# A change to a kernel

A Trainium2 kernel in Tile for eight cores. Each change is traced through the code before it is run; then its result is given, and at the end why.

## The inputs

From the reference program:

~~~python
kernel_name = 'mk_xattn_seq_d2_seqx_r2_433d2f'
~~~

The reference program's inputs, by name, type and shape, before any split over the cores:

~~~text
x: bfloat16 [4, 1024, 512]
ctx_1024: bfloat16 [4, 1024, 512]
L0_xattn_Wq1: bfloat16 [16, 512, 32]
L0_xattn_Wk1: bfloat16 [16, 512, 32]
L0_xattn_Wv1: bfloat16 [16, 512, 32]
L0_xattn_Wq2: bfloat16 [16, 512, 32]
L0_xattn_Wk2: bfloat16 [16, 512, 32]
L0_xattn_Wv2: bfloat16 [16, 512, 32]
L0_xattn_ln1_g: bfloat16 [512]
L0_xattn_ln1_b: bfloat16 [512]
L0_xattn_ln2_g: bfloat16 [512]
L0_xattn_ln2_b: bfloat16 [512]
L0_xattn_ln3_g: bfloat16 [512]
L0_xattn_ln3_b: bfloat16 [512]
L0_xattn_fc1_w: bfloat16 [512, 512]
L0_xattn_fc1_b: bfloat16 [512]
L0_xattn_fc2_w: bfloat16 [512, 512]
L0_xattn_fc2_b: bfloat16 [512]
~~~

## The kernel

This version passes the check below. Parts that the changes do not touch are left out, as marked.

~~~python
import numpy as np
import ml_dtypes
import concourse.bass as bass
import concourse.tile as tile
from concourse import mybir
from concourse.masks import make_identity
from concourse.libnrt import PhysicalAddress, get_dma_mask_from_physical, logical_to_physical_core_id
from concourse.kernels.custom_comms.operand import DstId, remote_transfer
BF = mybir.dt.bfloat16
F32 = mybir.dt.float32
ALU = mybir.AluOpType
ACTF = mybir.ActivationFunctionType
AX = mybir.AxisListType
H, D, DK, S, B = 16, 512, 32, 1024, 4
EPS = 1e-5
NPT = 17
PVLAG = 8
GROUPS = [list(range(8))]
SCALE = 1.0 / np.sqrt(32.0)
SAFE_LO, SAFE_HI = 1e-25, 1e30
def input_shard_spec():
    four = (("core_a", "core_b"), None, None)
    return {"x": four, "ctx_1024": four}
def _consts():
    p = np.arange(128)
    a = p % 64
    i = np.arange(64)
    diag = np.zeros((2, 128, 2, 64), np.float32)
    tidx = np.zeros((2, 128, 8), np.float32)
    tq = np.zeros((2, 128, 2, 4), np.float32)
    tkey = np.zeros((3, S), np.float32)
    for c in range(2):
        off = np.where(p < 64, c, 1 - c)
        tidx[c] = 128 * np.arange(8)[None, :] + 2 * a[:, None] + off[:, None]
        for qs in range(2):
            qoff = c if qs == 0 else 1 - c
            diag[c, :, qs] = (2 * a + off)[:, None] <= (2 * i + qoff)[None, :]
            tq[c, :, qs] = 256 * np.arange(4)[None, :] + 2 * p[:, None] + qoff
        tkey[c] = tidx[c].T.reshape(-1)
    tidx2 = np.zeros((128, 8), np.float32)
    for cp in range(2):
        for m in range(4):
            tidx2[:, cp * 4 + m] = 256 * m + 2 * p + cp
    tkey[2] = tidx2.T.reshape(-1)
    return diag.astype(ml_dtypes.bfloat16), tidx, tidx2, tkey, tq
def kernel(tc, ins, outs):
    nc = tc.nc
    x, ctx = ins["x"], ins["ctx_1024"]
    W = {k: ins["L0_xattn_" + k] for k in (
# ... lines 50 to 53 left out
    par = nc.snap(pid % 2)
# ... lines 55 to 57 left out
    diag_d = nc.inline_tensor(diag_np, name="diagc")
# ... lines 59 to 63 left out
    PE, ACT, DVE, POOL = (mybir.EngineType.PE, mybir.EngineType.Activation,
                          mybir.EngineType.DVE, mybir.EngineType.Pool)
    with ExitStack() as es:
        cp = es.enter_context(tc.tile_pool(name="const", bufs=1))
        big = es.enter_context(tc.tile_pool(name="big", bufs=1))
        stg = es.enter_context(tc.tile_pool(name="stg", bufs=3))
        ptp = es.enter_context(tc.tile_pool(name="pt", bufs=NPT))
        wk = es.enter_context(tc.tile_pool(name="wk", bufs=2))
        sm = es.enter_context(tc.tile_pool(name="sm", bufs=3))
        psp = es.enter_context(tc.tile_pool(name="ps", bufs=1, space=bass.MemoryType.PSUM))
        es.enter_context(tc.manual_schedule(engines={PE, ACT, DVE, POOL}))
        def bank(b, shape, dtype=F32):
            two = int(np.prod(shape[1:])) * (2 if dtype == BF else 4) > 2048
            return psp.tile(shape, dtype, name="bk%d%s" % (b, "w" if two else ""), offset=2048 * b)
        def pair_exchange(moves):
            dsts = [d for d, _ in moves]
            with tc.collective(replica_groups=GROUPS, shared_outs=dsts, sems=2) as cc:
                passed = cc.remote_sem_update_broadcast(cc.sems[1]).ins
                n = 0
                for arm in tc.SwitchCoreId([POOL], n=128):
                    to = logical_to_physical_core_id(arm.logical ^ 1, arm.node_id_4, trn_type="TRN2")
                    mask = get_dma_mask_from_physical(arm.pa.phys, to)
                    pa = PhysicalAddress.from_phys(to)
                    n = len(moves) * bin(mask).count("1")
                    for d, s in moves:
                        cc.remote_dma_fused([remote_transfer(
                            dst_ids=[DstId(rid=pa.rid, pnc=pa.pnc)], dma_engine_mask=mask,
                            remote_sem=cc.sems[0].sem, src=s, dst=d)])
                cc.wait_inc(cc.sems[0], n, acquire=dsts)
                cc.wait_inc(cc.sems[1], passed.remote_sem_inc(), acquire=dsts)
        x_sb = big.tile([128, 8, D], BF, name="x_sb", tag="A")
# ... lines 95 to 98 left out
        def load_half(name, eng, pool, dst=None, which=None):
            t = pool.tile([128, 8, 4, DK], BF, name="wst" if pool is stg else "w_" + name) if dst is None else dst
            wv = W[name].rearrange("(c h) (p j) k -> c p h (j k)", c=2, p=128)
            eng.dma_start(out=t[:].rearrange("p h j k -> p h (j k)") if dst is None else t,
                          in_=wv[bass.ds(par if which is None else which, 1)].squeeze(0))
            return t
        def relayout(dst, src, eng=None):
            (eng or nc.vector).tensor_copy(dst.rearrange("p j (h k) -> p h j k", k=DK), src)
        wk1n = load_half("Wk1", nc.sync, stg)
        wq1n = load_half("Wq1", nc.scalar, stg)
        wv1 = load_half("Wv1", nc.sync, big)
        x0T = cp.tile([128, 4], BF, name="x0T")
        nc.scalar.dma_start(out=x0T[:], in_=x[0, 0].rearrange("(p j) -> p j", p=128))
        diag = cp.tile([128, 2, 64], BF, name="diag")
        nc.scalar.dma_start(out=diag[:], in_=diag_d[bass.ds(par, 1)].squeeze(0))
        tidx = cp.tile([128, 8], F32, name="tidx")
        nc.scalar.dma_start(out=tidx[:], in_=tidx_d[bass.ds(par, 1)].squeeze(0))
        ctx_sb = big.tile([128, 2, 4, D], BF, name="ctx_sb")
        cv = ctx[0].rearrange("(m p two) d -> two p m d", p=128, two=2)
        for c in range(2):
            nc.sync.dma_start(out=ctx_sb[:, c], in_=cv[c])
        xo = big.tile([128, 4, D], BF, name="xo")
        xov = x[0].rearrange("(m p two) d -> two p m d", p=128, two=2)
        wk2n = load_half("Wk2", nc.sync, stg)
        wv2 = load_half("Wv2", nc.sync, big)
        nc.sync.dma_start(out=xo[:], in_=xov[bass.ds(par, 1)].squeeze(0))
        wq2n = stg.tile([128, 16, 4, DK], BF, name="wst")
# ... lines 126 to 128 left out
        for nme in ("fc1_w", "fc2_w"):
            t = stg.tile([128, 4, D], BF, name="wst")
            nc.sync.dma_start(out=t[:], in_=W[nme].rearrange("(c p) i -> p c i", p=128))
            fcn.append(t)
        tidx2 = cp.tile([128, 8], F32, name="tidx2")
        nc.sync.dma_start(out=tidx2[:], in_=tidx2_d[:, :])
        cols = cp.tile([128, 5, 4], BF, name="cols")
# ... lines 136 to 138 left out
        bc = {}
        for nme in ("ln1_g", "ln1_b", "ln2_g", "ln2_b", "fc2_b", "ln3_g", "ln3_b"):
            t = cp.tile([128, D], BF, name="bc_" + nme)
            nc.sync.dma_start(out=t[:], in_=W[nme][:].partition_broadcast(128))
            bc[nme] = t
        ident = cp.tile([128, 128], BF, name="ident")
        make_identity(nc, ident[:])
        ones = cp.tile([128, 128], BF, name="ones")
        nc.vector.memset(ones[:], 1.0)
        mhalf = cp.tile([128, 1], F32, name="mhalf")
        nc.vector.memset(mhalf[:], -0.5)
        colf = cp.tile([128, 5, 4], F32, name="colf")
        def vcopy(o, i):
            nc.vector.tensor_copy(o, i)
        def acopy(o, i):
            nc.scalar.copy(o, i)
        K1T = big.tile([128, 2, S], BF, name="K1T")
        Q1T = big.tile([128, 2, 2, 512], BF, name="Q1T")
        V1 = big.tile([128, 8, 8, 33], BF, name="V1")
        xT = big.tile([128, 4, S], BF, name="xT", tag="E")
        wk1 = big.tile([128, 4, 256], BF, name="wk1")
        wq1 = big.tile([128, 4, 256], BF, name="wq1")
        wk2 = big.tile([128, 4, 256], BF, name="wk2")
        wq2 = big.tile([128, 4, 512], BF, name="wq2")
        ctxT = big.tile([128, 4, S], BF, name="ctxT")
        V2 = [big.tile([128, 8, 8, 33], BF, name="V2_%d" % i) for i in range(2)]
        lens = cp.tile([128, 2, H], F32, name="lens")
        dnx = [0]
        def dn(shape, dtype=F32):
            dnx[0] ^= 1
            return bank(6 + dnx[0], shape, dtype)
        def qcols(k, qs):
            return xT[:, k, :].rearrange("p (j two i) -> p j two i", two=2, i=64)[:, :, qs, :]
        def projT(dst, w, chunk, rhs_of_k, cpy, b=None):
            ps = dn([128, 512]) if b is None else bank(b, [128, 512])
            for k in range(4):
                nc.tensor.matmul(ps[:], w[:, k, 128 * chunk:128 * chunk + 128], rhs_of_k(k),
                                 start=(k == 0), stop=(k == 3))
            cpy(dst, ps[:])
        def k1_half(chunk, half, cpy=vcopy, b=None):
            projT(K1T[:, chunk, half * 512:(half + 1) * 512], wk1, chunk,
                  lambda k: xT[:, k, half * 512:(half + 1) * 512], cpy, b)
        def q1_set(chunk, qs, cpy=vcopy, b=None):
            projT(Q1T[:, qs, chunk, :], wq1, chunk, lambda k: qcols(k, qs), cpy, b)
        def vproj2(dst, w, src, t, cpy=vcopy, b=None):
            ps = dn([128, 2, 256]) if b is None else bank(b, [128, 2, 256])
            for i in range(2):
                for k in range(4):
                    nc.tensor.matmul(ps[:, i, :], src[:, k, (t + i) * 128:(t + i + 1) * 128], w[:, :, k, :],
                                     start=(k == 0), stop=(k == 3))
            cpy(dst[:, t:t + 2, :, 0:32], ps[:].rearrange("p t (h k) -> p t h k", k=32))
        def block_q0(q0, name, n):
            bd = cp.tile([128, n, 4], BF, name="bd_" + name)
            nc.vector.memset(bd[:], 0.0)
            for j in range(4):
                vcopy(bd[32 * j:32 * j + 32, :, j], q0[32 * j:32 * j + 32, :])
            return bd
        def row0_energy(ps, kt, bd, n):
            for t in range(8):
                for ch in range(n):
                    nc.tensor.matmul(ps[:, t, 4 * ch:4 * ch + 4], kt(ch)[:, t * 128:(t + 1) * 128],
                                     bd[:, ch, :], start=True, stop=True)
        def row0_count(ps, n, m1):
            nz = sm.tile([128, 8, H], F32, name="nz")[:, :, 0:n]
            nc.vector.tensor_scalar(nz, ps[:], 0.0, None, op0=ALU.not_equal)
            if m1 is not None:
                nc.vector.tensor_tensor(nz, nz, m1.unsqueeze(2).broadcast_to([128, 8, n]), op=ALU.mult)
            cnt = sm.tile([128, H], F32, name="cnt")[:, 0:n]
            nc.vector.tensor_reduce(cnt, nz.rearrange("p t h -> p h t"), axis=AX.X, op=ALU.add)
            cntb = sm.tile([128, H], BF, name="cntb")[:, 0:n]
            vcopy(cntb, cnt)
            return cntb
        def allsum(cntb, n, b=None):
            pl = dn([128, n]) if b is None else bank(b, [128, n])
            nc.tensor.matmul(pl[:], ones[:], cntb, start=True, stop=True)
            return pl
        def len_mask(pl, n, tix, ln):
            vcopy(ln, pl[:])
            vm = sm.tile([128, 8, H], F32, name="vm")[:, :, 0:n]
            nc.vector.tensor_tensor(vm, tix[:].unsqueeze(2).broadcast_to([128, 8, n]),
                                    ln.unsqueeze(1).broadcast_to([128, 8, n]), op=ALU.is_lt)
            return vm
        def mask_v(V, vm, h0, n, eng):
            eng.tensor_tensor(V[:, :, h0:h0 + n, :], V[:, :, h0:h0 + n, :],
                              vm.unsqueeze(3).broadcast_to([128, 8, n, 33]), op=ALU.mult)
        nc.gpsimd.memset(V1[:, :, :, 32], 1.0)
        nc.gpsimd.memset(V2[0][:, :, :, 32], 1.0)
        for j in range(8):
            ps = bank((6, 7, 4, 5)[j % 4], [128, 4, 128], BF)
            for k in range(4):
                nc.tensor.transpose(ps[:, k, :], x_sb[:, j, k::4], ident[:])
            (acopy if j % 2 else vcopy)(xT[:, :, j * 128:(j + 1) * 128], ps[:])
            if j == 3:
                relayout(wk1[:], wk1n)
                relayout(wq1[:], wq1n)
        k1_half(0, 0, acopy, 6)
        q1_set(0, 1, vcopy, 7)
        k1_half(0, 1, acopy, 4)
        q0ps = bank(5, [128, 2])
        q0 = cp.tile([128, 2], BF, name="q0")
        m0 = cp.tile([128, 4], F32, name="m0")
        def phase1_gen():
            for t in range(0, 8, 2):
                vproj2(V1, wv1, xT, t, vcopy)
                yield
                if t == 2:
                    for ch in range(2):
                        for k in range(4):
                            nc.tensor.matmul(q0ps[:, ch:ch + 1], wq1[:, k, 128 * ch:128 * ch + 128], x0T[:, k:k + 1],
                                             start=(k == 0), stop=(k == 3))
                    vcopy(q0[:], q0ps[:])
                    bd1 = block_q0(q0, "q1", 2)
            k1_half(1, 0)
            yield
            k1_half(1, 1)
            yield
            q1_set(1, 1, acopy)
            yield
            ps = dn([128, 8, 8])
            row0_energy(ps, lambda ch: K1T[:, ch], bd1, 2)
            cb = row0_count(ps, 8, None)
            yield
            q1_set(0, 0, acopy)
            pl = allsum(cb, 8)
            vm = len_mask(pl, 8, tidx, lens[:, 0, 0:8])
            for h0 in (0, 4):
                mask_v(V1, vm[:, :, h0:h0 + 4], h0, 4, nc.vector)
            yield
            q1_set(1, 0, vcopy)
            yield
            for k in range(4):
                ps = dn([128, S], BF)
                for j in range(8):
                    nc.tensor.transpose(ps[:, j * 128:(j + 1) * 128], ctx_sb[:, j // 4, j % 4, k::4], ident[:])
                (acopy if k % 2 else vcopy)(ctxT[:, k, :], ps[:])
                if k == 1:
                    relayout(wk2[:], wk2n)
                yield
            for ch in range(2):
                for half in range(2):
                    projT(K2T[0][:, ch, half * 512:(half + 1) * 512], wk2, ch,
                          lambda k: ctxT[:, k, half * 512:(half + 1) * 512], acopy if half else vcopy)
                    yield
            for t in range(0, 8, 2):
                vproj2(V2[0], wv2, ctxT, t, vcopy)
                yield
            yield
            pair_exchange([(K2T[1], K2T[0]), (V2[1][:], V2[0][:])])
            nc.vector.tensor_reduce(m0[:], xo[:], axis=AX.X, op=ALU.max, apply_absolute_value=True)
            nc.vector.tensor_scalar(m0[:], m0[:], 0.0, None, op0=ALU.is_gt)
            yield
            relayout(wq2[:], wq2n[:])
            vcopy(colf[:], cols[:])
            yield
        fT = [big.tile([128, 4, D], BF, name="fT%d" % n) for n in range(2)]
        def fc_gen():
            for n in range(2):
                for i in range(4):
                    ps = bank(7, [128, 512], BF)
                    for o in range(4):
                        nc.tensor.transpose(ps[:, o * 128:(o + 1) * 128], fcn[n][:, o, i * 128:(i + 1) * 128], ident[:])
                    vcopy(fT[n][:, i, :], ps[:])
                    yield
        def step(g, n=1):
            for _ in range(n):
                if next(g, "end") == "end":
                    return False
            return True
        K2all = big.tile([128, 2, 2, S], BF, name="K2all", tag="A")
        K2T = [K2all[:, i] for i in range(2)]
        z1 = big.tile([128, 4, D], F32, name="z1", tag="C")
        zo = big.tile([128, 4, 256], F32, name="zo")
        zx = big.tile([128, 4, 256], BF, name="zx")
        zr = big.tile([128, 4, 256], BF, name="zr")
        Dall = big.tile([128, 2, 4, H], F32, name="Dall")
        pend = []
        pvt = {}
        def burst1(qs, ch, j):
            w = 512 - 64 * j
            tiles = [bank(2 * p, [128, 2, 512]) for p in range(2)]
            for r in range(4):
                nc.tensor.matmul(tiles[r // 2][:, r % 2, 0:w], K1T[32 * r:32 * r + 32, ch, j * 128:(j + 1) * 128],
                                 Q1T[32 * r:32 * r + 32, qs, ch, 64 * j:512], start=True, stop=True)
            pts = []
            for p in range(2):
                pt = ptp.tile([128, 2, 512], BF, name="pt")
                nc.scalar.activation(pt[:, :, 64 * j:512], tiles[p][:, :, 0:w], ACTF.Exp, scale=SCALE)
                nc.gpsimd.tensor_tensor(pt[:, :, 64 * j:64 * j + 64], pt[:, :, 64 * j:64 * j + 64],
                                        diag[:, qs].unsqueeze(1).broadcast_to([128, 2, 64]), op=ALU.mult)
                if j % 2:
                    nc.gpsimd.memset(pt[:, :, 64 * j - 64:64 * j], 0.0)
                pts.append(pt)
            pend.append((qs, ch, j, pts))
        def evac1(qs, ch, ms):
            nm = len(ms)
            sl = slice(ms[0], ms[0] + nm)
            po = big.tile([128, 2, 4, 2, 33], F32, name="po1")
            for p in range(2):
                (acopy if p else vcopy)(po[:, p, 0:nm], pvt[p][:, sl])
            dst = zo if qs == 0 else zx
            for p in range(2):
                h0 = 4 * ch + 2 * p
                dv = Dall[:, 0, sl, 8 * qs + h0:8 * qs + h0 + 2]
                vcopy(dv, po[:, p, 0:nm, :, 32])
                ri = sm.tile([128, 4, 2], F32, name="ri")
                nc.vector.reciprocal(ri[:, 0:nm], dv)
                nc.vector.tensor_tensor(
                    dst[:, sl, 32 * h0:32 * h0 + 64].rearrange("p m (h k) -> p m h k", h=2),
                    po[:, p, 0:nm, :, 0:32], ri[:, 0:nm].unsqueeze(3).broadcast_to([128, nm, 2, 32]), op=ALU.mult)
        def add_own(m, z1):
            cs = bass.ds(co, 256)
            nc.vector.scalar_tensor_tensor(z1[:, m, cs], zo[:, m, :], m0[:, m:m + 1], xo[:, m, cs],
                                           op0=ALU.mult, op1=ALU.add)
        def add_recv(m, z1):
            cs = bass.ds(cn, 256)
            nc.vector.scalar_tensor_tensor(z1[:, m, cs], zr[:, m, :], m0[:, m:m + 1], xo[:, m, cs],
                                           op0=ALU.mult, op1=ALU.add)
        co = nc.snap(par * 256)
        cn = nc.snap(npar * 256)
        def pv1(qs, ch, j, pts):
            for p in range(2):
                if j == 0:
                    pvt[p] = bank(4 + p, [128, 4, 2, 33])
                pv = pvt[p]
                for m in range(j // 2, 4):
                    for h in range(2):
                        nc.tensor.matmul(pv[:, m, h, :], pts[p][:, h, m * 128:(m + 1) * 128],
                                         V1[:, j, 4 * ch + 2 * p + h, :],
                                         start=(j == 0 and m == 0 and h == 0), stop=(j == 7 and h == 1),
                                         skip_group_check=True)
            if (qs, ch) != (0, 1):
                if j == 7:
                    evac1(qs, ch, [0, 1, 2, 3])
            elif j % 2:
                m = j // 2
                evac1(0, 1, [m])
                add_own(m, z1)
                ln1(m)
                if m:
                    q2(m - 1)
        def ln_stats(y):
            st = sm.tile([128, 6], F32, name="st")
            nc.vector.bn_stats(st[:], y)
            mv = sm.tile([128, 2], F32, name="mv")
            nc.vector.bn_aggr(mv[:], st[:])
            nc.vector.tensor_scalar(mv[:, 1:2], mv[:, 1:2], EPS, None, op0=ALU.add)
            rs = sm.tile([128, 1], F32, name="rs")
            nc.gpsimd.tensor_tensor(rs[:], mv[:, 1:2], mhalf[:], op=ALU.pow)
            return mv, rs
        def ln_apply(o, y, mv, rs, g, b):
            nc.vector.scalar_tensor_tensor(y, y, mv[:, 0:1], bc[g][:], op0=ALU.subtract, op1=ALU.mult)
            nc.vector.scalar_tensor_tensor(o, y, rs[:], bc[b][:], op0=ALU.mult, op1=ALU.add)
        def transpose4(src_bf, strided, b):
            ps = bank(b, [128, 512], BF)
            for k in range(4):
                s = src_bf[:, k::4] if strided else src_bf[:, k * 128:(k + 1) * 128]
                nc.tensor.transpose(ps[:, k * 128:(k + 1) * 128], s, ident[:])
            return ps
        def evac_gb(ps, ig, name, engs):
            xt = wk.tile([128, 4, 128], BF, name=name)
            for k in range(4):
                src = ps[:, k * 128:(k + 1) * 128]
                if engs[k] == "A":
                    nc.scalar.activation(xt[:, k, :], src, ACTF.Identity, scale=colf[:, ig, k:k + 1],
                                         bias=colf[:, ig + 1, k:k + 1])
                else:
                    nc.vector.tensor_scalar(xt[:, k, :], src, colf[:, ig, k:k + 1], colf[:, ig + 1, k:k + 1],
                                            op0=ALU.mult, op1=ALU.add)
            return xt
        x1b = big.tile([128, 4, D], BF, name="x1b")
        mine = cp.tile([128, 8], BF, name="mine")
        m1o = cp.tile([128, 4], F32, name="m1o")
        Q2T = big.tile([128, 4, 512], BF, name="Q2T")
        absj = cp.tile([128, D], BF, name="absj")
        def ln1(m, zt=None):
            zt = z1 if zt is None else zt
            mv, rs = ln_stats(zt[:, m, :])
            ln_apply(x1b[:, m, :], zt[:, m, :], mv, rs, "ln1_g", "ln1_b")
            nc.scalar.activation(absj[:], x1b[:, m, :], ACTF.Abs, accum_out=m1o[:, m:m + 1])
        def q2(m):
            ps = transpose4(x1b[:, m, :], True, 7)
            xt = wk.tile([128, 4, 128], BF, name="xt")
            acopy(xt[:], ps[:].rearrange("p (k t) -> p k t", k=4))
            ps = bank(6, [128, 512])
            for ch in range(4):
                for k in range(4):
                    nc.tensor.matmul(ps[:, ch * 128:(ch + 1) * 128], wq2[:, k, 128 * ch:128 * ch + 128], xt[:, k, :],
                                     start=(k == 0), stop=(k == 3))
            vcopy(Q2T[:, :, m * 128:(m + 1) * 128], ps[:].rearrange("p (c t) -> p c t", c=4))
        def k2ch(ch):
            return K2T[ch // 2][:, ch % 2]
        extra = cp.tile([128, H], F32, name="extra")
        every = cp.tile([128, 8, 8], BF, name="every")
        m1k = cp.tile([128, 8], F32, name="m1k")
        def share_row0():
            nc.vector.tensor_scalar(m1o[:], m1o[:], 0.0, None, op0=ALU.is_gt)
            vcopy(mine[:, 0:4], m1o[:])
            vcopy(mine[:, 4:8], Q2T[:, :, 0])
            with tc.collective(replica_groups=GROUPS, shared_outs=[every[:]], sems=1) as cc:
                (recv,) = cc.sems
                inc = cc.remote_dma_broadcast_einops(every[:], mine[:], remote_sem=recv, repeat="R p f -> S p R f")
                cc.wait_inc(recv, inc, acquire=[every[:]])
        def cross_mask_gen():
            sel = cp.tile([128, 2, 8], BF, name="sel")
            vcopy(sel[:], every[:].rearrange("p (b c) f -> p b c f", c=2)[:, bass.ds(bat, 1)].squeeze(1))
            vcopy(m1k[:].rearrange("p (c m) -> p c m", c=2), sel[:, :, 0:4])
            q02 = cp.tile([128, 2, 2], BF, name="q02")
            q0v = sel[:, 0, 4:8].rearrange("p (a c) -> p a c", a=2)
            vcopy(q02[:, 0, :], q0v[:, bass.ds(par, 1)].squeeze(1))
            vcopy(q02[:, 1, :], q0v[:, bass.ds(npar, 1)].squeeze(1))
            bd2 = block_q0(q02[:].rearrange("p a c -> p (a c)"), "q2", 4)
            yield
            ps = bank(7, [128, 8, H])
            row0_energy(ps, k2ch, bd2, 4)
            cb = row0_count(ps, H, m1k[:])
            yield
            pl = allsum(cb, H, 7)
            vm2 = len_mask(pl, H, tidx2, lens[:, 1, :])
            kv = sm.tile([128, 8, H], F32, name="kv")
            nc.vector.tensor_tensor(kv[:], vm2, m1k[:].unsqueeze(2).broadcast_to([128, 8, H]), op=ALU.mult)
            for g, eng in ((0, nc.vector), (1, nc.gpsimd), (2, nc.vector), (3, nc.gpsimd)):
                mask_v(V2[g // 2], kv[:, :, 4 * g:4 * g + 4], 4 * (g % 2), 4, eng)
            ex = sm.tile([128, 8, H], F32, name="ex")
            nc.vector.tensor_tensor(ex[:], vm2, kv[:], op=ALU.subtract)
            exc = sm.tile([128, H], F32, name="exc")
            nc.vector.tensor_reduce(exc[:], ex[:].rearrange("p t h -> p h t"), axis=AX.X, op=ALU.add)
            excb = sm.tile([128, H], BF, name="excb")
            vcopy(excb[:], exc[:])
            yield
            pse = allsum(excb[:], H, 7)
            vcopy(extra[:], pse[:])
            yield
        scr = [0]
        def next_sc(shape):
            t = bank(2 * (scr[0] % 3), shape)
            scr[0] += 1
            return t
        z2s = {}
        pv2t = [None]
        def burst2(m, ch, half, mid):
            tiles = [next_sc([128, 2, 4, 128]) for _ in range(2)]
            kt = k2ch(ch)
            for tt in range(4):
                t = half * 4 + tt
                for r in range(4):
                    nc.tensor.matmul(tiles[r // 2][:, r % 2, tt, :], kt[32 * r:32 * r + 32, t * 128:(t + 1) * 128],
                                     Q2T[32 * r:32 * r + 32, ch, m * 128:(m + 1) * 128], start=True, stop=True)
            pts = []
            for p in range(2):
                pt = ptp.tile([128, 2, 4, 128], BF, name="pt")
                nc.scalar.activation(pt[:], tiles[p][:], ACTF.Exp, scale=SCALE)
                pts.append(pt)
                if p == 0:
                    for f in mid:
                        f()
            pend.append((m, ch, half, pts))
        def pv2(m, ch, half, pts):
            if ch % 2 == 0 and half == 0:
                pv2t[0] = bank(6, [128, 8, 33])
            pv = pv2t[0]
            for r in range(4):
                for tt in range(4):
                    t = half * 4 + tt
                    hh = 4 * (ch % 2) + r
                    nc.tensor.matmul(pv[:, hh, :], pts[r // 2][:, r % 2, tt, :], V2[ch // 2][:, t, hh, :],
                                     start=(hh == 0 and t == 0), stop=(t == 7), skip_group_check=True)
            if ch % 2 == 1 and half == 1:
                oc = ch // 2
                if oc == 0:
                    z2s[m] = wk.tile([128, D], F32, name="z2")
                po = wk.tile([128, 8, 33], F32, name="po")
                vcopy(po[:], pv[:])
                dsl = Dall[:, 1, m, 8 * oc:8 * oc + 8]
                nc.vector.tensor_tensor(dsl, po[:, :, 32], extra[:, 8 * oc:8 * oc + 8], op=ALU.add)
                ri = sm.tile([128, 8], F32, name="ri2")
                nc.vector.reciprocal(ri[:], dsl)
                nc.vector.tensor_scalar(ri[:], ri[:], m1o[:, m:m + 1], None, op0=ALU.mult)
                zz = wk.tile([128, 8, 32], F32, name="zz")
                nc.vector.tensor_tensor(zz[:], po[:, :, 0:32], ri[:].unsqueeze(2).broadcast_to([128, 8, 32]), op=ALU.mult)
                add2(m, oc, zz[:].rearrange("p h k -> p (h k)"))
                if oc == 1:
                    chains.append(post(m))
                    if m == 3:
                        chains.append(flag_gen())
        def add2(m, oc, zz):
            cs = bass.ds(cn if oc else co, 256)
            nc.vector.tensor_tensor(z2s[m][:, cs], zz, x1b[:, m, cs], op=ALU.add)
        chains = []
        mids = []
        ga_tags = ["E", "C", "E", "C"]
        def post(m):
            tail = m == 3
            z2 = z2s[m]
            mv, rs = ln_stats(z2[:])
            xh = wk.tile([128, D], BF, name="xh")
            nc.vector.tensor_scalar(xh[:], z2[:], mv[:, 0:1], rs[:], op0=ALU.subtract, op1=ALU.mult)
            if not tail:
                yield
                yield
            ps = transpose4(xh, False, 7)
            xt = evac_gb(ps, 1, "xt", "AVAV" if tail else "VVVV")
            x2 = wk.tile([128, D], BF, name="x2")
            ln_apply(x2[:], z2[:], mv, rs, "ln2_g", "ln2_b")
            x2b = wk.tile([128, D], BF, name="x2b")
            nc.vector.scalar_tensor_tensor(x2b[:], bc["fc2_b"][:], m0[:, m:m + 1], x2[:], op0=ALU.mult, op1=ALU.add)
            yield
            ps = bank(7, [128, 512])
            hT = wk.tile([128, 4, 128], BF, name="hT")
            for o in range(4):
                for i in range(4):
                    nc.tensor.matmul(ps[:, o * 128:(o + 1) * 128], fT[0][:, i, o * 128:(o + 1) * 128], xt[:, i, :],
                                     start=(i == 0), stop=(i == 3))
            for o in range(4):
                src = ps[:, o * 128:(o + 1) * 128]
                if tail and o % 2 == 0:
                    nc.scalar.activation(hT[:, o, :], src, ACTF.Relu, bias=colf[:, 0, o:o + 1])
                else:
# ... lines 556 to 560 left out
            y3 = wk.tile([128, D], F32, name="y3")
            nc.vector.scalar_tensor_tensor(y3[:], ps2[:], m0[:, m:m + 1], x2b[:], op0=ALU.mult, op1=ALU.add)
            mv, rs = ln_stats(y3[:])
            xh = wk.tile([128, D], BF, name="xh")
            nc.vector.tensor_scalar(xh[:], y3[:], mv[:, 0:1], rs[:], op0=ALU.subtract, op1=ALU.mult)
            if not tail:
                yield
                yield
            ps = transpose4(xh, True, 7)
            xt3 = evac_gb(ps, 3, "xt3", "AVAV" if tail else "VVVV")
            x3 = wk.tile([128, D], BF, name="x3")
            ln_apply(x3[:], y3[:], mv, rs, "ln3_g", "ln3_b")
            yield
            s1 = next_sc([128, S])
            nm = sm.tile([128, 1], F32, name="nm")
            for half in range(2):
                for k in range(4):
                    nc.tensor.matmul(s1[:, half * 512:(half + 1) * 512], xt3[:, k, :],
                                     ctxT[:, k, half * 512:(half + 1) * 512], start=(k == 0), stop=(k == 3))
            pr = wk.tile([128, S], BF, name="pr")
            rsum = sm.tile([128, 1], F32, name="rsum")
# ... lines 582 to 589 left out
            pT = wk.tile([128, S], BF, name="pT")
# ... lines 591 to 596 left out
            rr = sm.tile([128, 1], F32, name="rr")
            nc.vector.reciprocal(rr[:], rsum[:])
            ob = wk.tile([128, D], BF, name="ob")
# ... lines 600 to 602 left out
            ga = big.tile([128, 8, D], BF, name="ga", tag=ga_tags[m])
# ... lines 604 to 610 left out
        flagi = cp.tile([128, 1], mybir.dt.int32, name="flagi")
        def flag_gen():
            lo = sm.tile([128, 128], F32, name="lo")
# ... lines 614 to 616 left out
            okm = sm.tile([128, 1], F32, name="okm")
            nc.vector.tensor_reduce(okm[:], lo[:], axis=AX.X, op=ALU.min)
            bad = cp.tile([128, 2], BF, name="bad")
            nc.vector.tensor_scalar(bad[:], okm[:].broadcast_to([128, 2]), 0.5, None, op0=ALU.is_lt)
            yield
            bads = cp.tile([128, 8, 2], BF, name="bads")
# ... lines 623 to 627 left out
            yield
            fps = bank(6, [128, 16])
            nc.tensor.matmul(fps[:], ones[:], bads[:].rearrange("p r f -> p (r f)"), start=True, stop=True)
            fm = sm.tile([128, 1], F32, name="fm")
            nc.vector.tensor_reduce(fm[:], fps[:], axis=AX.X, op=ALU.max)
            vcopy(flagi[:], fm[:])
            yield
        bg = phase1_gen()
        LAG1 = 6
        for sl in range(32):
            qs, ch, j = 1 - sl // 16, (sl // 8) % 2, sl % 8
            burst1(qs, ch, j)
            step(bg, 2 if sl < 5 else 1)
            lag = LAG1 if sl < 24 else min(LAG1, max(1, 31 - sl))
            if sl == 4:
                step(bg)
            if sl == 27:
                for m in range(4):
                    add_recv(m, z1)
            while len(pend) > lag:
                pv1(*pend.pop(0))
            if sl == 22:
                pair_exchange([(zr[:], zx[:])])
        while step(bg):
            pass
        while pend:
            pv1(*pend.pop(0))
        def bubble_gen():
            share_row0()
            yield
            q2(3)
            yield
            yield from fcg
            yield from cross_mask_gen()
        fcg = fc_gen()
        bg = bubble_gen()
        q2(2)
        for sl in range(32):
            mid, mids = mids, []
            burst2(sl // 8, (sl % 8) // 2, sl % 2, mid)
            step(bg, 3 if sl < 3 else 1)
            lag = PVLAG if sl < 10 else max(1, PVLAG - (sl - 9))
            while len(pend) > lag:
                pv2(*pend.pop(0))
            chains = [c for c in chains if step(c)]
        while step(bg):
            pass
        while pend:
            pv2(*pend.pop(0))
        while chains:
            for f in mids:
                f()
            mids = []
            chains = [c for c in chains if step(c)]
        def attn_max(e, pen, qt, kt, vt, tkey, lim, mrow, z, mk):
# ... lines 683 to 692 left out
            nm = sm.tile([128, 1], F32, name="nm")
            nc.vector.tensor_reduce(nm[:], e[:], axis=AX.X, op=ALU.max, negate=True)
            nc.vector.tensor_scalar(nm[:], nm[:], float(SCALE), None, op0=ALU.mult)
            P = ptp.tile([128, S], BF, name="pt")
            den = sm.tile([128, 1], F32, name="rsum")
# ... lines 698 to 701 left out
            PT = ptp.tile([128, S], BF, name="pt")
# ... lines 703 to 709 left out
        with tc.If(flag > 0):
            lenm = sm.tile([128, 2, H], F32, name="lenm")
            tq = sm.tile([128, 2, 4], F32, name="tq")
            nc.sync.dma_start(out=tq[:], in_=tq_d[bass.ds(par, 1)].squeeze(0))
            tkey = stg.tile([128, S], F32, name="wst")
            pen = stg.tile([128, S], F32, name="wst")
            mrow = stg.tile([128, S], F32, name="wst")
            e = big.tile([128, S], F32, name="e_max", tag="E")
            nc.sync.dma_start(out=tkey[:], in_=tkey_d[bass.ds(par, 1), :].squeeze(0).partition_broadcast(128))
            nc.vector.tensor_scalar(lenm[:, 0, 0:8], lens[:, 0, 0:8], -1.0, None, op0=ALU.add)
            z1s = big.tile([128, 4, D], F32, name="z1", tag="C")
            ga_tags[:] = "CCCC"
            for qs in (1, 0):
                for m in range(4):
                    for h in range(8):
                        ch, r = h // 4, h % 4
                        lim = sm.tile([128, 1], F32, name="nm1")
# ... lines 727 to 741 left out
            for t in range(8):
                dg = wk.tile([128, 128], BF, name="xh")
# ... lines 744 to 754 left out
            for m in range(4):
                z2s[m] = wk.tile([128, D], F32, name="z2")
                for oc in range(2):
                    zz = wk.tile([128, 8, 32], F32, name="zz")
# ... lines 759 to 769 left out
~~~

## The check

Each version is built for the chip and then run in the instruction-level simulator with its race detector on. The run must end, and the outputs must be finite and agree with the reference within bounds. A version can fail by a data race, a semaphore race, a deadlock, NaN or inf, wrong values, a read of memory that it has not written, or a refusal by the build. The simulator fills memory that was never written with NaN and refuses most reads of bytes that still belong to an earlier tile. Tile gives a tile its slot at its first write; tiles of one tag take their slots in the order in which the code first writes them, while other ready work may be reordered; a deadlock over slots is found when the kernel is built. The race detector takes semaphore waits and drains, with what follows from them, as order. Queue order serves between TensorE's matmuls and transposes, except in the row-tile case below; on another engine it does not order a compute instruction's write after an earlier compute instruction's read, whatever the distance. It also counts as data races, when nothing orders them, two engines on one PSUM bank and 32-partition quadrant, reads included; two matmuls from different row tiles of one tiling mode into one bank and quadrant; and two Pool instructions in which different Q7 cores both read or both write the same 16 partitions, the cores being counted from each operand's start partition. A wait on an engine's compute instruction covers its earlier compute instructions. Most reads of SBUF or PSUM bytes last written under another tensor's name are refused, padding included.

## Change 1, to the kernel above

~~~diff
--- before.py
+++ after.py
@@ -13,8 +13,8 @@
 AX = mybir.AxisListType
 H, D, DK, S, B = 16, 512, 32, 1024, 4
 EPS = 1e-5
-NPT = 17
-PVLAG = 8
+NPT = 16
+PVLAG = 7
 GROUPS = [list(range(8))]
 SCALE = 1.0 / np.sqrt(32.0)
 SAFE_LO, SAFE_HI = 1e-25, 1e30
@@ -25,7 +25,7 @@
     p = np.arange(128)
     a = p % 64
     i = np.arange(64)
-    diag = np.zeros((2, 128, 2, 64), np.float32)
+    diag = np.zeros((2, 128, 2, 2, 64), np.float32)
     tidx = np.zeros((2, 128, 8), np.float32)
     tq = np.zeros((2, 128, 2, 4), np.float32)
     tkey = np.zeros((3, S), np.float32)
@@ -34,7 +34,7 @@
         tidx[c] = 128 * np.arange(8)[None, :] + 2 * a[:, None] + off[:, None]
         for qs in range(2):
             qoff = c if qs == 0 else 1 - c
-            diag[c, :, qs] = (2 * a + off)[:, None] <= (2 * i + qoff)[None, :]
+            diag[c, :, qs] = ((2 * a + off)[:, None] <= (2 * i + qoff)[None, :])[:, None]
             tq[c, :, qs] = 256 * np.arange(4)[None, :] + 2 * p[:, None] + qoff
         tkey[c] = tidx[c].T.reshape(-1)
     tidx2 = np.zeros((128, 8), np.float32)
@@ -109,8 +109,8 @@
         wv1 = load_half("Wv1", nc.sync, big)
         x0T = cp.tile([128, 4], BF, name="x0T")
         nc.scalar.dma_start(out=x0T[:], in_=x[0, 0].rearrange("(p j) -> p j", p=128))
-        diag = cp.tile([128, 2, 64], BF, name="diag")
-        nc.scalar.dma_start(out=diag[:], in_=diag_d[bass.ds(par, 1)].squeeze(0))
+        diag = cp.tile([128, 2, 128], BF, name="diag")
+        nc.scalar.dma_start(out=diag[:], in_=diag_d[bass.ds(par, 1)].squeeze(0).rearrange("p q a i -> p q (a i)"))
         tidx = cp.tile([128, 8], F32, name="tidx")
         nc.scalar.dma_start(out=tidx[:], in_=tidx_d[bass.ds(par, 1)].squeeze(0))
         ctx_sb = big.tile([128, 2, 4, D], BF, name="ctx_sb")
@@ -178,6 +178,13 @@
         def k1_half(chunk, half, cpy=vcopy, b=None):
             projT(K1T[:, chunk, half * 512:(half + 1) * 512], wk1, chunk,
                   lambda k: xT[:, k, half * 512:(half + 1) * 512], cpy, b)
+        def q1_part(chunk, qs, part, cpy=vcopy, b=None):
+            ps = dn([128, 256]) if b is None else bank(b, [128, 256])
+            for k in range(4):
+                v = xT[:, k, :].rearrange("p (j two i) -> p j two i", two=2, i=64)
+                nc.tensor.matmul(ps[:], wq1[:, k, 128 * chunk:128 * chunk + 128], v[:, 4 * part:4 * part + 4, qs, :],
+                                 start=(k == 0), stop=(k == 3))
+            cpy(Q1T[:, qs, chunk, 256 * part:256 * part + 256], ps[:])
         def q1_set(chunk, qs, cpy=vcopy, b=None):
             projT(Q1T[:, qs, chunk, :], wq1, chunk, lambda k: qcols(k, qs), cpy, b)
         def vproj2(dst, w, src, t, cpy=vcopy, b=None):
@@ -223,17 +230,23 @@
                               vm.unsqueeze(3).broadcast_to([128, 8, n, 33]), op=ALU.mult)
         nc.gpsimd.memset(V1[:, :, :, 32], 1.0)
         nc.gpsimd.memset(V2[0][:, :, :, 32], 1.0)
-        for j in range(8):
+        def x_tile(j, cpy):
             ps = bank((6, 7, 4, 5)[j % 4], [128, 4, 128], BF)
             for k in range(4):
                 nc.tensor.transpose(ps[:, k, :], x_sb[:, j, k::4], ident[:])
-            (acopy if j % 2 else vcopy)(xT[:, :, j * 128:(j + 1) * 128], ps[:])
-            if j == 3:
-                relayout(wk1[:], wk1n)
-                relayout(wq1[:], wq1n)
+            cpy(xT[:, :, j * 128:(j + 1) * 128], ps[:])
+        for j in range(4):
+            x_tile(j, acopy if j % 2 else vcopy)
+        relayout(wk1[:], wk1n)
+        relayout(wq1[:], wq1n)
+        for j in range(4, 6):
+            x_tile(j, acopy)
         k1_half(0, 0, acopy, 6)
-        q1_set(0, 1, vcopy, 7)
-        k1_half(0, 1, acopy, 4)
+        q1_part(0, 1, 0, vcopy, 7)
+        k1_half(1, 0, acopy, 0)
+        q1_part(1, 1, 0, vcopy, 1)
+        for j in range(6, 8):
+            x_tile(j, acopy if j == 6 else vcopy)
         q0ps = bank(5, [128, 2])
         q0 = cp.tile([128, 2], BF, name="q0")
         m0 = cp.tile([128, 4], F32, name="m0")
@@ -248,11 +261,12 @@
                                              start=(k == 0), stop=(k == 3))
                     vcopy(q0[:], q0ps[:])
                     bd1 = block_q0(q0, "q1", 2)
-            k1_half(1, 0)
+            k1_half(0, 1)
             yield
             k1_half(1, 1)
             yield
-            q1_set(1, 1, acopy)
+            q1_part(0, 1, 1)
+            q1_part(1, 1, 1)
             yield
             ps = dn([128, 8, 8])
             row0_energy(ps, lambda ch: K1T[:, ch], bd1, 2)
@@ -273,6 +287,9 @@
                 (acopy if k % 2 else vcopy)(ctxT[:, k, :], ps[:])
                 if k == 1:
                     relayout(wk2[:], wk2n)
+                if k == 3:
+                    relayout(wq2[:], wq2n[:])
+                    vcopy(colf[:], cols[:])
                 yield
             for ch in range(2):
                 for half in range(2):
@@ -286,9 +303,6 @@
             pair_exchange([(K2T[1], K2T[0]), (V2[1][:], V2[0][:])])
             nc.vector.tensor_reduce(m0[:], xo[:], axis=AX.X, op=ALU.max, apply_absolute_value=True)
             nc.vector.tensor_scalar(m0[:], m0[:], 0.0, None, op0=ALU.is_gt)
-            yield
-            relayout(wq2[:], wq2n[:])
-            vcopy(colf[:], cols[:])
             yield
         fT = [big.tile([128, 4, D], BF, name="fT%d" % n) for n in range(2)]
         def fc_gen():
@@ -313,38 +327,36 @@
         Dall = big.tile([128, 2, 4, H], F32, name="Dall")
         pend = []
         pvt = {}
-        def burst1(qs, ch, j):
-            w = 512 - 64 * j
+        def burst1(qs, m, ch, js):
+            d = 64 if js[0] == 2 * m + 1 else 0
+            n = 128 * len(js)
             tiles = [bank(2 * p, [128, 2, 512]) for p in range(2)]
-            for r in range(4):
-                nc.tensor.matmul(tiles[r // 2][:, r % 2, 0:w], K1T[32 * r:32 * r + 32, ch, j * 128:(j + 1) * 128],
-                                 Q1T[32 * r:32 * r + 32, qs, ch, 64 * j:512], start=True, stop=True)
+            for i, j in enumerate(js):
+                o = d if i == 0 else 0
+                for r in range(4):
+                    nc.tensor.matmul(tiles[r // 2][:, r % 2, 128 * i + o:128 * i + 128],
+                                     K1T[32 * r:32 * r + 32, ch, j * 128:(j + 1) * 128],
+                                     Q1T[32 * r:32 * r + 32, qs, ch, m * 128 + o:m * 128 + 128], start=True, stop=True)
             pts = []
             for p in range(2):
                 pt = ptp.tile([128, 2, 512], BF, name="pt")
-                nc.scalar.activation(pt[:, :, 64 * j:512], tiles[p][:, :, 0:w], ACTF.Exp, scale=SCALE)
-                nc.gpsimd.tensor_tensor(pt[:, :, 64 * j:64 * j + 64], pt[:, :, 64 * j:64 * j + 64],
-                                        diag[:, qs].unsqueeze(1).broadcast_to([128, 2, 64]), op=ALU.mult)
-                if j % 2:
-                    nc.gpsimd.memset(pt[:, :, 64 * j - 64:64 * j], 0.0)
+                if d:
+                    nc.gpsimd.memset(pt[:, :, 0:64], 0.0)
+                nc.scalar.activation(pt[:, :, d:n], tiles[p][:, :, d:n], ACTF.Exp, scale=SCALE)
+                if d:
+                    nc.gpsimd.tensor_tensor(pt[:, :, 64:192], pt[:, :, 64:192],
+                                            diag[:, qs].unsqueeze(1).broadcast_to([128, 2, 128]), op=ALU.mult)
                 pts.append(pt)
-            pend.append((qs, ch, j, pts))
-        def evac1(qs, ch, ms):
-            nm = len(ms)
-            sl = slice(ms[0], ms[0] + nm)
-            po = big.tile([128, 2, 4, 2, 33], F32, name="po1")
-            for p in range(2):
-                (acopy if p else vcopy)(po[:, p, 0:nm], pvt[p][:, sl])
-            dst = zo if qs == 0 else zx
-            for p in range(2):
-                h0 = 4 * ch + 2 * p
-                dv = Dall[:, 0, sl, 8 * qs + h0:8 * qs + h0 + 2]
-                vcopy(dv, po[:, p, 0:nm, :, 32])
-                ri = sm.tile([128, 4, 2], F32, name="ri")
-                nc.vector.reciprocal(ri[:, 0:nm], dv)
-                nc.vector.tensor_tensor(
-                    dst[:, sl, 32 * h0:32 * h0 + 64].rearrange("p m (h k) -> p m h k", h=2),
-                    po[:, p, 0:nm, :, 0:32], ri[:, 0:nm].unsqueeze(3).broadcast_to([128, nm, 2, 32]), op=ALU.mult)
+            pend.append((qs, m, ch, js, pts))
+        units = []
+        for qs in (1, 0):
+            for m in range(4):
+                for ch in range(2):
+                    if m < 2:
+                        units.append((qs, m, ch, [1, 0] if m == 0 else [3, 2, 0, 1]))
+                    else:
+                        units.append((qs, m, ch, [0, 1, 2, 3]))
+                        units.append((qs, m, ch, [5, 4] if m == 2 else [7, 6, 4, 5]))
         def add_own(m, z1):
             cs = bass.ds(co, 256)
             nc.vector.scalar_tensor_tensor(z1[:, m, cs], zo[:, m, :], m0[:, m:m + 1], xo[:, m, cs],
@@ -355,27 +367,26 @@
                                            op0=ALU.mult, op1=ALU.add)
         co = nc.snap(par * 256)
         cn = nc.snap(npar * 256)
-        def pv1(qs, ch, j, pts):
-            for p in range(2):
-                if j == 0:
-                    pvt[p] = bank(4 + p, [128, 4, 2, 33])
-                pv = pvt[p]
-                for m in range(j // 2, 4):
-                    for h in range(2):
-                        nc.tensor.matmul(pv[:, m, h, :], pts[p][:, h, m * 128:(m + 1) * 128],
-                                         V1[:, j, 4 * ch + 2 * p + h, :],
-                                         start=(j == 0 and m == 0 and h == 0), stop=(j == 7 and h == 1),
-                                         skip_group_check=True)
-            if (qs, ch) != (0, 1):
-                if j == 7:
-                    evac1(qs, ch, [0, 1, 2, 3])
-            elif j % 2:
-                m = j // 2
-                evac1(0, 1, [m])
-                add_own(m, z1)
-                ln1(m)
-                if m:
-                    q2(m - 1)
+        def pv1(qs, m, ch, js, pts):
+            first, last = js[0] in (0, 1, 3), js[0] == 2 * m + 1
+            if ch == 0 and first:
+                pvt[0] = bank(4 + m % 2, [128, 8, 33])
+            pv = pvt[0]
+            for r in range(4):
+                for i, j in enumerate(js):
+                    nc.tensor.matmul(pv[:, 4 * ch + r, :], pts[r // 2][:, r % 2, i * 128:(i + 1) * 128],
+                                     V1[:, j, 4 * ch + r, :], start=(ch == 0 and r == 0 and first and i == 0),
+                                     stop=(last and i == len(js) - 1), skip_group_check=True)
+            if ch == 1 and last:
+                dv = Dall[:, 0, m, 8 * qs:8 * qs + 8]
+                vcopy(dv, pv[:, :, 32])
+                ri = sm.tile([128, 8], F32, name="ri")
+                nc.vector.reciprocal(ri[:], dv)
+                nc.vector.tensor_tensor((zx if qs else zo)[:, m, :].rearrange("p (h k) -> p h k", k=32),
+                                        pv[:, :, 0:32], ri[:].unsqueeze(2).broadcast_to([128, 8, 32]), op=ALU.mult)
+                if qs == 0:
+                    add_own(m, z1)
+                    ln1(m)
         def ln_stats(y):
             st = sm.tile([128, 6], F32, name="st")
             nc.vector.bn_stats(st[:], y)
@@ -386,8 +397,12 @@
             nc.gpsimd.tensor_tensor(rs[:], mv[:, 1:2], mhalf[:], op=ALU.pow)
             return mv, rs
         def ln_apply(o, y, mv, rs, g, b):
-            nc.vector.scalar_tensor_tensor(y, y, mv[:, 0:1], bc[g][:], op0=ALU.subtract, op1=ALU.mult)
-            nc.vector.scalar_tensor_tensor(o, y, rs[:], bc[b][:], op0=ALU.mult, op1=ALU.add)
+            nc.vector.scalar_tensor_tensor(y, y, mv[:, 0:1], g, op0=ALU.subtract, op1=ALU.mult)
+            nc.vector.scalar_tensor_tensor(o, y, rs[:], b, op0=ALU.mult, op1=ALU.add)
+        def gain_bias(o, xh, g, b, eng):
+            t = wk.tile([128, D], F32, name="gb")
+            eng.tensor_tensor(t[:], xh[:], g, op=ALU.mult)
+            eng.tensor_tensor(o[:], t[:], b, op=ALU.add)
         def transpose4(src_bf, strided, b):
             ps = bank(b, [128, 512], BF)
             for k in range(4):
@@ -409,12 +424,11 @@
         mine = cp.tile([128, 8], BF, name="mine")
         m1o = cp.tile([128, 4], F32, name="m1o")
         Q2T = big.tile([128, 4, 512], BF, name="Q2T")
-        absj = cp.tile([128, D], BF, name="absj")
         def ln1(m, zt=None):
             zt = z1 if zt is None else zt
             mv, rs = ln_stats(zt[:, m, :])
-            ln_apply(x1b[:, m, :], zt[:, m, :], mv, rs, "ln1_g", "ln1_b")
-            nc.scalar.activation(absj[:], x1b[:, m, :], ACTF.Abs, accum_out=m1o[:, m:m + 1])
+            ln_apply(x1b[:, m, :], zt[:, m, :], mv, rs, bc["ln1_g"][:], bc["ln1_b"][:])
+            nc.vector.tensor_reduce(m1o[:, m:m + 1], x1b[:, m, :], axis=AX.X, op=ALU.max, apply_absolute_value=True)
         def q2(m):
             ps = transpose4(x1b[:, m, :], True, 7)
             xt = wk.tile([128, 4, 128], BF, name="xt")
@@ -428,6 +442,7 @@
         def k2ch(ch):
             return K2T[ch // 2][:, ch % 2]
         extra = cp.tile([128, H], F32, name="extra")
+        bb = cp.tile([128, 4, D], BF, name="bb")
         every = cp.tile([128, 8, 8], BF, name="every")
         m1k = cp.tile([128, 8], F32, name="m1k")
         def share_row0():
@@ -528,6 +543,7 @@
         ga_tags = ["E", "C", "E", "C"]
         def post(m):
             tail = m == 3
+            reng = nc.vector if tail else nc.gpsimd
             z2 = z2s[m]
             mv, rs = ln_stats(z2[:])
             xh = wk.tile([128, D], BF, name="xh")
@@ -537,10 +553,8 @@
                 yield
             ps = transpose4(xh, False, 7)
             xt = evac_gb(ps, 1, "xt", "AVAV" if tail else "VVVV")
-            x2 = wk.tile([128, D], BF, name="x2")
-            ln_apply(x2[:], z2[:], mv, rs, "ln2_g", "ln2_b")
             x2b = wk.tile([128, D], BF, name="x2b")
-            nc.vector.scalar_tensor_tensor(x2b[:], bc["fc2_b"][:], m0[:, m:m + 1], x2[:], op0=ALU.mult, op1=ALU.add)
+            gain_bias(x2b, xh, bc["ln2_g"][:], bb[:, m, :], reng)
             yield
             ps = bank(7, [128, 512])
             hT = wk.tile([128, 4, 128], BF, name="hT")
@@ -569,7 +583,7 @@
             ps = transpose4(xh, True, 7)
             xt3 = evac_gb(ps, 3, "xt3", "AVAV" if tail else "VVVV")
             x3 = wk.tile([128, D], BF, name="x3")
-            ln_apply(x3[:], y3[:], mv, rs, "ln3_g", "ln3_b")
+            gain_bias(x3, xh, bc["ln3_g"][:], bc["ln3_b"][:], nc.gpsimd)
             yield
             s1 = next_sc([128, S])
             nm = sm.tile([128, 1], F32, name="nm")
@@ -634,38 +648,39 @@
             yield
         bg = phase1_gen()
         LAG1 = 6
-        for sl in range(32):
-            qs, ch, j = 1 - sl // 16, (sl // 8) % 2, sl % 8
-            burst1(qs, ch, j)
-            step(bg, 2 if sl < 5 else 1)
-            lag = LAG1 if sl < 24 else min(LAG1, max(1, 31 - sl))
-            if sl == 4:
-                step(bg)
-            if sl == 27:
-                for m in range(4):
-                    add_recv(m, z1)
-            while len(pend) > lag:
+        for sl, u in enumerate(units):
+            burst1(*u)
+            step(bg, 2 if sl < 4 else 1)
+            while len(pend) > LAG1:
                 pv1(*pend.pop(0))
-            if sl == 22:
+            if sl == 19:
                 pair_exchange([(zr[:], zx[:])])
+            if sl >= 20:
+                add_recv(sl - 20, z1)
+                nc.gpsimd.tensor_scalar(bb[:, sl - 20, :], bc["fc2_b"][:], m0[:, sl - 20:sl - 19], None, op0=ALU.mult)
         while step(bg):
             pass
         while pend:
             pv1(*pend.pop(0))
         def bubble_gen():
             share_row0()
+            q2(1)
+            yield
+            q2(2)
             yield
             q2(3)
             yield
             yield from fcg
             yield from cross_mask_gen()
+            for m in range(4):
+                nc.gpsimd.tensor_tensor(bb[:, m, :], bb[:, m, :], bc["ln2_b"][:], op=ALU.add)
         fcg = fc_gen()
         bg = bubble_gen()
-        q2(2)
+        q2(0)
         for sl in range(32):
             mid, mids = mids, []
             burst2(sl // 8, (sl % 8) // 2, sl % 2, mid)
-            step(bg, 3 if sl < 3 else 1)
+            step(bg, 2 if sl < 6 else 1)
             lag = PVLAG if sl < 10 else max(1, PVLAG - (sl - 9))
             while len(pend) > lag:
                 pv2(*pend.pop(0))
~~~

### Trace

1. The diff, hunk by hunk.
- `NPT` goes 17 to 16 and `PVLAG` 8 to 7: tag `pt` and the lag of `pv2`.
- `diag` becomes [2,128,2,2,64] in DRAM and [128,2,128] in SBUF.
- `q1_part` projects half of a Q1 set into `Q1T` columns 256·part onwards.
- `x_tile` reorders the x transposes; projections of the first half now use banks 6, 7, 0, 1.
- `phase1_gen` moves `k1_half(0, 1)`, both `q1_part(.., 1)`, `wq2` and `colf`.
- `burst1`, `units` and `pv1` go per query block m; banks 0 to 3 and 4 + m%2. `evac1` and `po1` go.
- `ln_apply` takes access patterns; `gain_bias` (tag `gb`) and `bb` are new; `absj` and `x2` go.
- The main loop has new trips, and `add_recv` moves. `bubble_gen` takes q2(1) to q2(3) and the second write of `bb`.

2. Are the masks right? `burst1` with js = [1, 0], m = 0 has d = 64 and n = 256. Slot 0 is j = 1, written in columns 64:128; slot 1 is j = 0, columns 128:256. The mask covers `pt[:, :, 64:192]`: the diagonal of j = 1 on queries 64:128, then of j = 0 on queries 0:64. Columns 0:64 get the memset. For [3,2,0,1], [5,4] and [7,6,4,5] the same two slots lead. The new `[:, None]` broadcasts [128,1,64] into [128,2,64]. All columns that `pv1` reads are written; the masks close.

3. Do the row tiles collide? Tile r//2, half r%2 gives banks 0, 1, 2, 3 to r = 0..3, so each row tile has its own bank. The earlier use of banks 0 and 1 by `k1_half(1, 0, acopy, 0)` and `q1_part(1, 1, 0, vcopy, 1)` is evacuated by copies that the next writer must wait for. Closed.

4. Are the accumulation bits right? `start=(ch == 0 and r == 0 and first and i == 0)` is the first matmul issued into the bank. The Trainium skill's PSUM page says that it clears the bits of the whole bank on the written quadrants, and that later matmuls without it overwrite where the bit is clear. The other seven heads thus start by overwriting and then add. For m = 2, [0,1,2,3] is first and [5,4] last; for m = 3 likewise with [7,6,4,5]. The tile is 264 fp32, 1056 B, in one bank. Closed.

5. Are operands emitted before `burst1` needs them? Yields 1 to 8 fall in trips 0 to 3. Yield 5 is `k1_half(0, 1)`, 6 is `k1_half(1, 1)`, 7 both second `q1_part` calls. Unit 4 is (1,2,0,[0,1,2,3]) and reads Q1T columns 256:384, emitted in trip 3. V1 is masked in yield 9, trip 4; the first `pv1` is in trip 6. Closed.

6. Slots of `pt`: phase 1 holds 6 units, 12 tiles, plus 2 new, 14 of 16. Phase 2 holds 7 units, 14 tiles, plus 2, exactly 16. The former 18 against 17 needed only a wait for the oldest `pv2`, which does not depend on the new Exp. Closed.

7. Space: −2048 (`pt`), +256 (`diag`), −1024 (`absj`), +4096 (`bb`), −2112 (`po1`), +4096 (`gb`), −2048 (`x2`) = +1216 B. The total is close to the usable space of about 208 KiB: about 105344 (big), 12288 (stg), 32768 (pt), 38976 (wk), 13280 (const), 9792 (sm) = 212448, counting the printed tiles. Tiles in the omitted lines cannot be counted, so no refusal follows from this.

8. Does each block's `z1` have both halves before `ln1` reads it? There are 12 units per qs. Units 0 to 11 are qs = 1; 12 is (0,0,0,[1,0]), 13 is (0,0,1,[1,0]), 14 and 15 are m = 1, 16 to 19 are m = 2, 20 to 23 are m = 3. `while len(pend) > LAG1: pv1(*pend.pop(0))` pops unit 0 in trip 6, and unit sl − 6 in trip sl. So unit 13 is popped in trip 19.

9. For unit 13, `first, last` are both true (1 == 2·0 + 1), ch = 1 and qs = 0. After zo come `add_own(m, z1)` and `ln1(m)` for m = 0. `add_own` writes only `z1[:, 0, cs]` with `cs = bass.ds(co, 256)`, half the row. `ln1(0)` calls `ln_stats(zt[:, m, :])`, and `nc.vector.bn_stats(st[:], y)` reads all 512 columns.

10. Who writes the other 256 columns? Before `ln1` reads them, only `add_recv`, at `cn`. It stands under `if sl >= 20:` as `add_recv(sl - 20, z1)`, so block 0 is written in trip 20. Even the exchange that fills `zr` comes after the pop of trip 19. The vector engine keeps code order under `manual_schedule`, so no reordering rescues it. No dependency in this kernel holds the read for a write traced later. In the kernel before, all four `add_recv` calls stood at sl == 27, ahead of the pops of the final (0, 1) group.

11. Could those bytes hold something else? `z1` is the first tile of tag `C` in pool `big` with one buffer; `ga` and `z1s` come later. The bytes were never written, on every core, whichever half `cn` is. Block 1 repeats this: unit 15 is popped in trip 21, and `add_recv(1, z1)` follows the pop in that trip. Blocks 2 and 3 end in units 19 and 23, popped after the loop, and are fine.

12. The remaining places. `m0` is emitted in yield 24, trip 19, before that trip's pop. `zx` is complete by trip 17. In phase 2 q2(3) ends in trip 1, before `pv2` takes bank 6 in trip 7; V2 is masked in trip 7 ahead of that pop; `extra` is emitted in trip 8 and used in trip 10; the second `bb` write falls in trip 9, and `post(0)` starts in trip 12. The Pool operands of `gain_bias` and `bb` lie in SBUF. These close; the omitted lines of `post` and the fallback are not judged.

13. One fault is certain on every schedule: `bn_stats` in `ln1(0)` reads 256 columns of `z1` per partition that nothing has written, before `add_recv(0, z1)`. The forecast is a read of never-written memory; its NaN fill would otherwise carry through `rs` into `x1b` as NaN.

Verdict before the run: it reads memory that it has not written, or goes out of bounds (chance of passing: 3 in 100).

### Result

The version read memory that it had not written, or went out of bounds.

~~~text
concourse.bass_interp.WorkerFailure: Worker process crashed during simulation: 1 (exit code 1), 2 (exit code 1), 3 (exit code 1), 4 (exit code 1), 5 (exit code 1), 6 (exit code 1), 7 (exit code 1), 8 (exit code 1)
Worker 1 raised RuntimeError: Attempt to read data for sbuf tensor z1_341 (id: 50) accessed memory that's partially uninitialized
(The other workers' errors are in this exception's `raised`, and on stderr.)
~~~

## Trying a fix

Steps 9 and 10 found this fault: the sbuf tensor z1_341 of Worker 1's message is `z1`, whose received half `ln1(0)` reads in trip 19. Blocks 0 and 1 both need `add_recv` before their pops, in trips 19 and 21.

~~~diff
--- before.py
+++ after.py
@@ -652,11 +652,11 @@
             burst1(*u)
             step(bg, 2 if sl < 4 else 1)
+            if sl == 19:
+                pair_exchange([(zr[:], zx[:])])
+            if 19 <= sl < 23:
+                add_recv(sl - 19, z1)
+                nc.gpsimd.tensor_scalar(bb[:, sl - 19, :], bc["fc2_b"][:], m0[:, sl - 19:sl - 18], None, op0=ALU.mult)
             while len(pend) > LAG1:
                 pv1(*pend.pop(0))
-            if sl == 19:
-                pair_exchange([(zr[:], zx[:])])
-            if sl >= 20:
-                add_recv(sl - 20, z1)
-                nc.gpsimd.tensor_scalar(bb[:, sl - 20, :], bc["fc2_b"][:], m0[:, sl - 20:sl - 19], None, op0=ALU.mult)
         while step(bg):
             pass
~~~

`add_recv` now writes blocks 0 to 3 in trips 19 to 22, ahead of each trip's pop. `zx` is complete since unit 11's pop in trip 17, and `m0` comes from trip 19's `step(bg)`. No tile is added, so space stays as built. Both exchanges now stand together, but every core sends before its dependents wait. What weighs most is a later fault in phase 2 or the rounding through bf16 `xh` and `bb`. Chance of passing: 83 in 100.

The patched version passed the check.

The run confirms that with `add_recv` ahead of the pops every read of `z1` finds both halves; the patched version was not run on a chip. It cures the fault. In trip 19 `add_recv(0, z1)`, which waits for the peer's `zr`, now stands ahead of the evacuation of block 0 in the vector engine's code. `ln1(0)` could instead be called after a later `add_recv(0, z1)`.

## Why change 1 failed

The rule that decides it is the check's: most reads of memory that was never written are refused, this one by `bn_stats` on the vector engine among them. The message names the tile and no instruction; in the printed code the first reader of `z1` is `nc.vector.bn_stats(st[:], y)`, called from `ln1(0)`. Before the change, `add_recv` ran for all four blocks in trip 27, and the first `ln1` came with the pop of unit 25 in trip 28. A chip would be harmed (not run): by the code, the statistics and `x1b` would come from whatever bytes lay there.

The trace in hindsight. The forecast was right. Steps 8 to 10 decided it, and they hold. The result settles that the build accepts the changed kernel. Step 7's total covers printed tiles alone, and the left-out lines of `post` and the fallback stayed unjudged. Step 10's claim that `manual_schedule` keeps code order on the vector engine rests on a guess about that call, but the missing write is traced after the read in any case. The second site, block 1 of step 11, is mended in the patched version, where `add_recv` writes block 1 in trip 20, ahead of unit 15's pop in trip 21. The pass bears out that no second fault was hidden behind the first, within what the check exercises.

To carry over. When a change regroups work so that a row block finishes earlier, list every writer of the full row that its consumer reads, and compare the trip of each, the half received from the peer included, with the trip in which the lag pops the consumer. Where the two trips are the same, as for block 1 here, compare their places in the code of that trip.
